# A change to a kernel

A Trainium2 kernel in raw Bass. Each change is traced through the code before it is run; then its result is given, and at the end why.

## The inputs

The reference program's inputs, by name, type and shape:

~~~text
x: float32 [16, 128, 256]
ctx_2048: float32 [16, 128, 256]
pos_BxS2: int32 [16, 128]
itok_BxS_4096_4607: int32 [16, 128]
L0_attn_wq: float32 [256, 256]
L0_attn_bq: float32 [256]
L0_attn_wk: float32 [256, 256]
L0_attn_bk: float32 [256]
L0_attn_wv: float32 [256, 256]
L0_attn_bv: float32 [256]
L0_attn_wo: float32 [256, 256]
L0_attn_bo: float32 [256]
L0_xattn_ssm_kernel: float32 [16, 256]
L0_xattn_D: float32 [16]
L0_ffn_gate_w: float32 [8, 256]
L0_ffn_w13: float32 [8, 512, 256]
L0_ffn_w2: float32 [8, 256, 256]
L0_ffn_sw1: float32 [256, 256]
L0_ffn_sw2: float32 [256, 256]
L0_ffn_sw3: float32 [256, 256]
L0_ffn_expert_bias: float32 [8]
L1_attn_Wq: float32 [256, 256]
L1_attn_Wk: float32 [256, 256]
L1_attn_Wv: float32 [256, 256]
L1_attn_Wo: float32 [256, 256]
L1_xattn_Wq: float32 [2048, 256]
L1_xattn_Wk: float32 [512, 256]
L1_xattn_Wv: float32 [512, 256]
L1_xattn_Wo: float32 [256, 2048]
L1_xattn_q_norm_w: float32 [128]
L1_xattn_k_norm_w: float32 [128]
L1_ffn_gate_w: float32 [16, 256]
L1_ffn_expert_gate_up: float32 [16, 352, 256]
L1_ffn_expert_down: float32 [16, 256, 176]
L1_ffn_shared_gate_up: float32 [1408, 256]
L1_ffn_shared_down: float32 [256, 704]
L1_ffn_shared_gate_vec: float32 [1, 256]
~~~

## The kernel

This version passes the check below. Parts that the changes do not touch are left out, as marked.

~~~python
from contextlib import ExitStack
import numpy as np
import concourse.bass as bass
from concourse import mybir
F32 = mybir.dt.float32
BF16 = mybir.dt.bfloat16
I32 = mybir.dt.int32
U32 = mybir.dt.uint32
ALU = mybir.AluOpType
ACT = mybir.ActivationFunctionType
AX = mybir.AxisListType
P = 128
NB = 16
D = 256
KC = D // P
NH = 16
LN_EPS = 1e-5
class Chain:
    def __init__(self, eng, sem, per, first=0):
        self.eng, self.sem, self.per, self.first = eng, sem, per, first
    def start(self, rnd):
        self.base, self.n = self.first + rnd * self.per, 0
    def link(self, ins):
        self.n += 1
        ins.then_inc(self.sem, 1)
        self.eng.wait_ge(self.sem, self.base + self.n)
    def end(self):
        assert self.n == self.per, (self.n, self.per)
class Loads:
    def __init__(self, nc, ctx, name, parts, room=None, behind=None):
        self.behind = behind
        self.sem = ctx.enter_context(nc.semaphore(name + "_loaded"))
# ... lines 33 to 69 left out
def periods(eng, period, first=1, last=2):
# ... lines 71 to 83 left out
def stage_semaphores(nc, ctx, prefix):
    made = []
    def sem(name):
        made.append(nc.alloc_semaphore(prefix + "_" + name))
        return made[-1]
# ... lines 89 to 95 left out
def bcast(ap, n):
    return ap.unsqueeze(2).to_broadcast([ap.shape[0], ap.shape[1], n])
# ... lines 98 to 102 left out
class ZeroRows:
    def __init__(self, nc, ctx, name, dram, rows, n):
        self.sem = ctx.enter_context(nc.semaphore(name + "_zeroed"))
        self.rows, self.n, self.total = rows, n, 16 * n
        self.dram = dram.rearrange("(n p r) d -> n p (r d)", p=P, n=n)
    def fetch(self, eng):
        for i in range(self.n):
            eng.dma_start(self.dram[i], self.rows).then_inc(self.sem, 16)
class Sorted:
    def __init__(self, sb, E, K, tiles):
        self.E, self.K, self.T = E, K, tiles
# ... lines 114 to 117 left out
        self.slot_u = sb("slot_u", [P, K, NB], U32)
# ... lines 119 to 125 left out
    def mark(self, nc, link, iota, idxf):
        E, K, four = self.E, self.K, [P, self.K, NB, self.E]
# ... lines 128 to 140 left out
    def place(self, nc, link, ps_rank, ps_count):
        E, K, cum = self.E, self.K, self.cum
# ... lines 143 to 154 left out
    def experts(self, nc, link, number):
        E, T = self.E, self.T
# ... lines 157 to 165 left out
    link(nc.vector.tensor_reduce(amax, v, AX.X, ALU.max, apply_absolute_value=True))
# ... lines 167 to 176 left out
def attention_stage(nc, g, name, w, biases, causal, to_conv, ahead, mxw=None):
    HD = D // NH
    X, ident = g["X"], g["ident"]
    with ExitStack() as ctx:
        sb = lambda n, s, dt=F32: ctx.enter_context(nc.sbuf_tensor(f"{name}_{n}", s, dt))
        sem = stage_semaphores(nc, ctx, name)
        ps = lambda n, s: ctx.enter_context(nc.psum_tensor(f"{name}_{n}", s, F32))
# ... lines 184 to 186 left out
        xs = sb("xs", [P, D])
# ... lines 188 to 195 left out
        sums = [sb(f"sums{u}", [P, NH]) for u in range(2)]
# ... lines 197 to 211 left out
        xs_in = sem("xs_in")
# ... lines 213 to 223 left out
        if mxw:
            mx_dram, mxq = mxw
# ... lines 226 to 232 left out
        with nc.Block() as block:
            @block.sync
            def _(sp):
                def row(b):
                    sp.wait_ge(xT_done, b)
                    sp.dma_start(xs[:], X[:, b, :]).then_inc(xs_in, 16)
                def weights(i, u):
                    if not isinstance(i, int):
                        sp.wait_ge(wq_ready, i - 1)
                    sp.dma_start(wv[u][:].rearrange("p n k -> p (n k)"),
                                 mx_dram[bass.ds(i, 1)].rearrange("a p k -> p (a k)")).then_inc(wv_in[u], 16)
# ... lines 244 to 260 left out
            def _(pe):
                pe.wait_ge(w.sem, w.total)
                pe.wait_ge(zeros_set, 1)
                def x_transposed(b):
                    pe.wait_ge(xs_in, 16 * b + 16)
# ... lines 266 to 285 left out
                def scores(b):
# ... lines 287 to 292 left out
                    for c in range(KC):
                        for r in range(4):
                            rows = slice(32 * r, 32 * r + 32)
# ... lines 296 to 305 left out
                def values(b, u, c):
                    if c == 0:
                        pe.wait_ge(v_in, b + 1)
                        if to_conv:
                            pe.wait_ge(nT_in, count(b - 1))
                        pe.wait_ge(y_read, b)
                    pe.wait_ge(pT_in, b * PG + 3 + c)
                    for e in range(2):
                        for t in range(4):
                            h = 8 * c + 2 * t + e
                            m = nc.tensor.matmul(ps_o[32 * t:32 * t + 32, 0, c, :], vz[u][:, h, :], probT[:, h, :],
                                                 start=e == 0, stop=e == 1)
                    if c == KC - 1:
                        m.then_inc(pv_done, 1)
# ... lines 320 to 332 left out
                def result_transposed(b, u):
                    pe.wait_ge(xn_ready, b + 1)
                    pe.wait_ge(nT_in, b)
                    pe.wait_ge(y_read, min(b + 2, NB) if isinstance(b, int) else b + 2)
# ... lines 337 to 339 left out
                def period(k, u, has):
                    if has(0):
                        scores(k)
                    if has(1):
                        x_transposed(k + 1)
                    if has(-1):
                        probs_transposed(k - 1, 0)
                        probs_transposed(k - 1, 1)
                    if has(-3) and to_conv:
                        result_transposed(k - 3, 1 - u)
                    if has(-1):
                        probs_transposed(k - 1, 2)
                        probs_transposed(k - 1, 3)
                        values(k - 1, 1 - u, 0)
                    if has(1):
                        project(k + 1)
                    if has(-1):
                        values(k - 1, 1 - u, 1)
                        sums_transposed(k - 1)
                    if has(1):
                        project_values(k + 1)
                    if has(-1):
                        output(k - 1)
# ... lines 363 to 367 left out
            def _(act):
# ... lines 369 to 407 left out
                def period(k, u, has):
                    if has(1):
                        x_in(k + 1)
                    if has(-1):
                        probs_in(k - 1, 0)
                        probs_in(k - 1, 1)
                    if has(-3) and to_conv:
                        result_in(k - 3)
                    if has(-1):
                        probs_in(k - 1, 2)
                        probs_in(k - 1, 3)
                    if has(0):
                        exps(k, u, 0)
                        exps(k, u, 1)
                    if has(1):
                        queries(k + 1)
                    if has(-1):
                        sums_in(k - 1)
                    if has(0):
                        exps(k, u, 2)
                        exps(k, u, 3)
# ... lines 429 to 432 left out
            def _(dve):
# ... lines 434 to 474 left out
                def reciprocals(b, u):
                    dve.wait_ge(p_ready, PG * b + PG)
                    dve.wait_ge(spread_ready, b)
                    nc.vector.reciprocal(rec[:], sums[u][:]).then_inc(rec_ready, 1)
# ... lines 479 to 509 left out
                def period(k, u, has):
                    quantise = mxw and (not isinstance(k, int) or 2 <= k < NB - 2)
                    if has(-1):
                        reciprocals(k - 1, 1 - u)
                    if has(0):
                        row_max(k)
                    if quantise:
                        weight_scales(k - 2, u)
                    if has(1):
                        keys(k + 1)
                    if has(-1):
                        divide(k - 1)
                    if has(1):
                        values_in(k + 1, 1 - u)
                    if quantise:
                        weights_rounded(k - 2, u)
                    if has(-1):
                        result(k - 1, 1 - u)
# ... lines 528 to 531 left out
            def _(pool):
# ... lines 533 to 537 left out
                def weights_scaled(i, u):
                    pool.wait_ge(winv_ready, i + 1)
                    nc.gpsimd.tensor_tensor(wv[u][:], wv[u][:], bcast(winv[u][:, :], BL), ALU.mult).then_inc(wscaled, 1)
                def weights_out(i, u):
                    pool.wait_ge(wrounded, i + 1)
                    nc.gpsimd.tensor_tensor(mxq[:, bass.ds(i, 1), :].rearrange("p a (n k) -> p (a n) k", k=BL), wv[u][:],
                                            bcast(wscale[u][:, :], BL), ALU.mult).then_inc(wq_ready, 1)
                def period(k, u, has):
                    quantise = mxw and (not isinstance(k, int) or 2 <= k < NB - 2)
                    if has(-1):
                        spread_reciprocals(k - 1)
                    if quantise:
                        weights_scaled(k - 2, u)
                        weights_out(k - 2, u)
                    if has(-1):
                        pool.wait_ge(ve_ready, k)
                        nc.gpsimd.tensor_tensor(rstd[:, 0:1], ve[:, 0:1], g["mhalf"][:, 0:1], ALU.pow).then_inc(rstd_ready, 1)
                periods(pool, period, *span)
def conv_stage(nc, g, w, th):
    H, I = 16, 8
    N = I * I * NB
    X, ident, QT, xT, gate = g["X"], g["ident"], g["QT"], g["xT"], w["gate"]
    with ExitStack() as ctx:
        sb = lambda n, s, dt=F32: ctx.enter_context(nc.sbuf_tensor(f"conv_{n}", s, dt))
        sem = stage_semaphores(nc, ctx, "conv")
# ... lines 563 to 582 left out
        with nc.Block() as block:
# ... lines 584 to 640 left out
            def _(act):
                act.wait_ge(w.sem, w.total)
                def head_pair(k):
                    for u in range(2):
                        h = 2 * k + u
                        act.wait_ge(y_done, count(h - 1))
                        nc.scalar.copy(toep[u][:], toeps[:, bass.ds(h, 1), :].rearrange("p a (c l) -> p (a c) l", c=2)).then_inc(toep_ready, 1)
# ... lines 648 to 687 left out
RHD = 128
MXE, MXK = 8, 2
MXTILES = 40
assert MXTILES * P >= NB * P * MXK + MXE * (P - 1) - P + 1
def mx_limits(nc, link, v, amax, least, most):
    link(nc.vector.tensor_reduce(amax, v, AX.X, ALU.max, apply_absolute_value=True))
    link(nc.vector.tensor_scalar(amax.bitcast(I32), amax.bitcast(I32), EXPONENT, None, ALU.bitwise_and))
    nc.vector.tensor_scalar(most, amax, 2.0 ** -118, 1.75, ALU.max, ALU.mult)
    return nc.vector.tensor_scalar(least, amax, 2.0 ** -118, ROUND * 2.0 ** -14, ALU.max, ALU.mult)
def mx_magic(nc, link, v, least, m):
    link(nc.vector.tensor_scalar(m.bitcast(I32), v.bitcast(I32), EXPONENT, None, ALU.bitwise_and))
    return nc.vector.scalar_tensor_tensor(m, m, ROUND, bcast(least, MXBL), ALU.mult, ALU.max)
def mx_clip(nc, link, out, v, most):
# ... lines 701 to 710 stand in the diff
    with ExitStack() as ctx:
        sb = lambda n, s, dt=F32: ctx.enter_context(nc.sbuf_tensor(f"mx_{n}", s, dt))
        bank = [ctx.enter_context(nc.psum_tensor(f"mx_bank{i}", [P, 512], F32)) for i in (0, 1, 4, 5, 6, 7)]
        bank16 = [ctx.enter_context(nc.psum_tensor(f"mx_half{i}", [P, 8, P], BF16)) for i in range(2)]
        sem = stage_semaphores(nc, ctx, "mx")
        sw13, sw2, ebias = w["sw13"], w["sw2"], w["ebias"]
        xT = g["xT"]
        acc = xT.rearrange("p b c s -> p b (c s)")
        sc, ch8 = sb("sc", [P, NB, E]), sb("ch8", [P, NB, E])
        m8, idx, idxf = sb("m8", [P, NB, 8]), sb("idx", [P, NB, 8], U32), sb("idxf", [P, NB, 8])
# ... lines 721 to 727 stand in the diff
        amax, xleast, xmost = sb("amax", [P, NX]), sb("xleast", [P, NX]), sb("xmost", [P, NX])
# ... lines 729 to 741 stand in the diff
        ps_t = bank[0][:, 0:F].rearrange("p (c s) -> p c s", c=F // P)
        ps_sy = bank[1][:, 0:D]
        ps_h = [bank[i] for i in (4, 5, 0, 1)]
# ... lines 745 to 747 left out
            sem("mask_ready"), sem("topn_ready"), sem("rank_done"), sem("slots_ready"), sem("map_ready"), sem("dve_route"))
        wt_done, wt_in, angles_in, angles_ready, trig_steps = (
            sem("wt_done"), sem("wt_in"), sem("angles_in"), sem("angles_ready"), sem("trig_steps"))
# ... lines 751 to 756 stand in the diff
            sem("hm_ready"), sem("hr_ready"), sem("hq_ready"), sem("dve_h"), sem("dve_clip"))
        qh_done, qh_in, y_done, y_in = sem("qh_done"), sem("qh_in"), sem("y_done"), sem("y_in")
        got_in = [sem(f"got_in{i}") for i in range(DEPTH)]
        sums, ve_ready, rstd_ready, x_out, dback, fence = (
            sem("sums"), sem("ve_ready"), sem("rstd_ready"), sem("x_out"), sem("dve_back"), sem("fence"))
        blocks = lambda a: a.rearrange("p t (n k) -> p (t n) k", k=MXBL)
        def groups(period, eng, lead, lag):
            def peeled(k):
                period(k // 2, k % 2, lambda i: 0 <= k + i < G)
            for k in range(-lead, 4):
                peeled(k)
            with eng.Fori(2, G // 2 - 1) as j:
                for u in range(2):
                    period(j, u, lambda i: True)
            for k in range(G - 2, G + lag):
                peeled(k)
        with nc.Block() as block:
# ... lines 774 to 779 stand in the diff
                    loads.fetch(sp)
# ... lines 781 to 795 stand in the diff
                    pe.wait_ge(wt_in, count(i - 1))
                    for t in range(WROWS):
                        for kc in range(KC):
# ... lines 799 to 827 left out
                def tokens_transposed(k):
                    u = k % 2
                    pe.wait_ge(xs_in[u], 16 * (k // 2) + 16)
# ... lines 831 to 834 left out
                    m.then_inc(xe_done, 1)
                def group_up(k, e):
                    pe.wait_ge(xe_in, k + 1)
                    for t in range(T):
                        pe.wait_ge(h_ready, count(T * (k - 1) + t + 1))
# ... lines 840 to 851 left out
                def group_down(k, e):
                    pe.wait_ge(qh_in, k + 1)
                    for t in range(T):
                        if t % 2 == 0:
                            pe.wait_ge(y_in, count(2 * (k - 1) + t // 2 + 1))
# ... lines 857 to 878 left out
                pe.wait_ge(sh_ready, FIRST)
                pe.wait_ge(acc_ready, FIRST)
                all_groups()
                pe.wait_ge(h_ready, MXTILES)
                shared_rows(FIRST, NB)
            @block.scalar
            def _(act):
# ... lines 886 to 893 left out
                def shared_silu(r):
                    act.wait_ge(up_done, r + 1)
                    act.wait_ge(sh_ready, count(r - 1))
                    nc.scalar.activation(sls[r % 2][:], ps_h[r % 2][:, 0:F], ACT.Silu).then_inc(ssilu, 1)
# ... lines 898 to 901 left out
                def weighted(i):
                    act.wait_ge(topn_ready, 1)
                    act.wait_ge(xq_ready, count(i - 1))
# ... lines 905 to 909 left out
                def period(j, u, has):
                    k = 2 * j + u
                    if has(1):
                        act.wait_ge(xe_done, k + 2)
                        if has(-1):
                            act.wait_ge(h_done, T * k)
                        nc.scalar.copy(xeT[1 - u].rearrange("p t c s -> p (t c) s"), ps_x[:]).then_inc(xe_in, 1)
                        for t in range(T):
                            act.wait_ge(h_done, T * (k + 1) + t + 1)
                            if has(0):
                                act.wait_ge(h_ready, T * k + t + 1)
                            nc.scalar.activation(sl[t][:], ps_h[t][:, 0:F], ACT.Silu).then_inc(silu_ready, 1)
                    if has(-1):
                        act.wait_ge(qh_done, k)
                        if has(-3):
                            act.wait_ge(y_done, 2 * (k - 2))
                        nc.scalar.copy(hqT[1 - u].rearrange("p t c s -> p (t c) s"), ps_q[:]).then_inc(qh_in, 1)
# ... lines 927 to 933 stand in the diff
                        weighted(i)
                    if i < FIRST:
                        shared_silu(i)
                    if i:
                        shared_in(i - 1)
                groups(period, act, 1, 1)
                for r in range(FIRST, NB + 1):
                    if r < NB:
                        shared_silu(r)
                    if r > FIRST:
# ... lines 944 to 946 left out
            def _(dve):
                ct = Chain(dve, trig_steps, 8)
                def angles(i):
                    if i == 0:
                        ct.start(0)
                        nc.vector.memset(quarter[:], float(np.pi / 2))
                        dve.wait_ge(angles_in, 32)
                        ct.link(nc.vector.tensor_copy(posf[:], pos[:]))
                        ct.link(nc.vector.tensor_tensor(sinv, bcast(posf[:, :], HF), freq[:, :].unsqueeze(1).to_broadcast([P, N, HF]), ALU.mult))
                    if i == 1:
                        ct.link(nc.vector.tensor_scalar(cosv, sinv, 1 / (2 * np.pi), None, ALU.mult))
                    if i == 2:
                        ct.link(nc.vector.tensor_scalar(cosv, cosv, NEAREST, NEAREST, ALU.add, ALU.subtract))
                    if i in (3, 4, 5):
                        ct.link(nc.vector.scalar_tensor_tensor(sinv, cosv, -TWO_PI[i - 3], sinv, ALU.mult, ALU.add))
                    if i == 6:
                        ct.link(nc.vector.tensor_scalar(sinv, sinv, 3.1415925, -3.1415925, ALU.min, ALU.max))
                    if i == 7:
                        nc.vector.scalar_tensor_tensor(cosv, sinv, -1.0, sinv, ALU.mult, ALU.max).then_inc(angles_ready, 1)
                        ct.end()
# ... lines 967 to 980 left out
                ch.link(nc.vector.tensor_tensor(order.slots.rearrange("p k b e -> p k (b e)"), order.oh.rearrange("p k b e -> p k (b e)"),
                                                sc.rearrange("p b e -> p (b e)").unsqueeze(1).to_broadcast([P, K, NB * E]), ALU.mult))
# ... lines 983 to 986 left out
                nc.vector.tensor_tensor(topn[:], top[:], den[:, :].unsqueeze(1).to_broadcast([P, K, NB]), ALU.mult).then_inc(topn_ready, 1)
                dve.wait_ge(rank_done, 1)
                order.place(nc, ch.link, ps_rank, ps_count).then_inc(slots_ready, 1)
                order.experts(nc, ch.link, g["number"]).then_inc(map_ready, 1)
                ch.end()
# ... lines 992 to 1005 stand in the diff
                    dve.wait_ge(ssilu, r + 1)
                    nc.vector.tensor_tensor(sh[r % 2][:], ps_h[r % 2][:, F:2 * F], sls[r % 2][:], ALU.mult).then_inc(sh_ready, 1)
                def accumulate(r):
                    dve.wait_ge(sy_done, r + 1)
                    nc.vector.tensor_tensor(acc[:, r, :], ps_sy, X[:, r, :], ALU.add).then_inc(acc_ready, 1)
                ch_ = Chain(dve, dh, 5)
                cc = Chain(dve, dc, 1)
# ... lines 1013 to 1018 stand in the diff
                            dve.wait_ge(silu_ready, T * k + t + 1)
                            nc.vector.tensor_tensor(hv[u][:, t, :], ps_h[t][:, F:2 * F], sl[t][:], ALU.mult).then_inc(h_ready, 1)
                        dve.wait_ge(h_ready, T * k + T)
                        ch_.start(k)
                        ch_.link(mx_limits(nc, ch_.link, blocks(hv[u]), amax[:], hleast[u][:], hmost[u][:]))
                    if has(-1):
                        cc.start(k - 1)
                        dve.wait_ge(hr_ready, k)
                        if has(-3):
                            dve.wait_ge(qh_done, k - 2)
                        mx_clip(nc, cc.link, blocks(hq[1 - u]), blocks(hv[1 - u]), hmost[1 - u][:, :]).then_inc(hq_ready, 1)
                        cc.end()
                    if has(0):
                        ch_.link(mx_magic(nc, ch_.link, blocks(hv[u]), hleast[u][:, :], blocks(hm[u])))
                        nc.vector.tensor_tensor(hv[u][:], hv[u][:], hm[u][:], ALU.add).then_inc(hm_ready, 1)
                        ch_.end()
# ... lines 1035 to 1041 stand in the diff
                    layer_norm_stats(nc, cb.link, acc[:, b, :], stats, mv[:, b, :], ve[:, b:b + 1], fence).then_inc(ve_ready, 1)
                def normalise(b):
                    dve.wait_ge(rstd_ready, b + 1)
                    nc.vector.tensor_scalar(X[:, b, :], acc[:, b, :], mv[:, b, 0:1], rstd[:, b:b + 1], ALU.subtract,
                                            ALU.mult).then_inc(x_out, 1)
                for i in range(NPAIR):
                    shared_hidden(i)
                    quantise(i)
                    if i:
# ... lines 1051 to 1062 stand in the diff
                            combine(b)
                            if b:
                                normalise(b - 1)
                        done += 2
# ... lines 1067 to 1071 left out
                cb.end()
                dve.wait_ge(x_out, NB)
            @block.gpsimd
# ... lines 1075 to 1107 stand in the diff
    with eng.Fori(0, NB // 2) as k:
        for u in range(2):
            body(2 * k + u, u)
# ... lines 1111 to 1129 left out
def cross_stage(nc, g, w, ctx_rows, cos_t, sin_t, ahead):
    H, KH, HD, HF = 16, 4, RHD, RHD // 2
    REP, NG, NT, NP_ = H // KH, KH, 2, H // 2
    EPS, SCALE = 1e-6, float(np.float32(1.0) / np.sqrt(np.float32(HD)))
    X, ident = g["X"], g["ident"]
    with ExitStack() as ctx:
        sb = lambda n, s, dt=F32: ctx.enter_context(nc.sbuf_tensor(f"x_{n}", s, dt))
        ps = lambda n, s, dt=F32: ctx.enter_context(nc.psum_tensor(f"x_{n}", s, dt))
# ... lines 1138 to 1140 left out
        xs, xT, cT = sb("xs", [P, D]), sb("xT", [P, KC, P]), sb("cT", [P, KC, P])
# ... lines 1142 to 1151 left out
        mx, nb, sums, rsum = sb("mx", [P, H]), sb("nb", [P, H]), sb("sums", [P, H]), sb("rsum", [P, H])
# ... lines 1153 to 1156 left out
        F = [ps(f"F{i}", [P, REP, P]) for i in range(4)]
# ... lines 1158 to 1162 left out
        sem = stage_semaphores(nc, ctx, "x")
# ... lines 1164 to 1168 left out
        with nc.Block() as block:
            @block.sync
            def _(sp):
                def row(b):
                    sp.wait_ge(S["xT_done"], b)
                    sp.dma_start(xs[:], X[:, b, :]).then_inc(S["xs_in"], 16)
                    sp.wait_ge(S["v_done"], 2 * b)
                    sp.dma_start(cT[:], ctx_rows[b] if isinstance(b, int) else
                                 ctx_rows[bass.ds(b, 1)].rearrange("a p c s -> p (a c) s")).then_inc(S["cT_in"], 16)
# ... lines 1178 to 1181 left out
            def _(pe):
# ... lines 1183 to 1200 left out
                def front(b, u, i):
                    if i == 0:
                        pe.wait_ge(S["xs_in"], 16 * b + 16)
# ... lines 1204 to 1243 left out
                def values(b, u, j):
                    pe.wait_ge(S["pT_in"], NP_ * b + 2 * j + 2)
                    pe.wait_ge(S["oT_in"], NG * b + j)
                    for kt in range(NT):
                        m = nc.tensor.matmul(ps_o.rearrange("p r d -> p (r d)"), v[u][:, kt, j * HD:(j + 1) * HD],
                                             pT[j % 2][:, kt].rearrange("p r s -> p (r s)"), start=kt == 0, stop=kt == NT - 1)
                    m.then_inc(S["pv_done"], 1)
# ... lines 1251 to 1276 left out
            def _(act):
                def square_queries(b, j):
                    act.wait_ge(S["q_done"], NG * b + j + 1)
                    act.wait_ge(S["q_parts"], count(NG * b + j - 1))
                    nc.scalar.activation(sqq[j % 2][:], F[QBANK[j]][:], ACT.Square).then_inc(S["qsq_ready"], 1)
                def take_queries(b, u, j):
                    act.wait_ge(S["qT_done"], NG * b + j + 1)
                    nc.scalar.copy(qT[u][:, j], F[QBANK[j]][:]).then_inc(S["qT_in"], 1)
                def front(b, u, i):
                    if i == 0:
                        act.wait_ge(S["xT_done"], b + 1)
                        act.wait_ge(S["q_done"], NG * b)
                        nc.scalar.copy(xT[:], F[0][:, 0:KC, :]).then_inc(S["xT_in"], 1)
                    if i == 1:
                        for t_ in range(NT):
                            act.wait_ge(S["k_done"], NT * b + t_ + 1)
                            act.wait_ge(S["k_parts"], count(NT * b + t_ - 1))
                            nc.scalar.activation(sqk[t_][:], F[t_][:], ACT.Square).then_inc(S["ksq_ready"], 1)
                    if i == 2:
                        act.wait_ge(S["pv_done"], count(NG * b - NG))
                        for t_ in range(NT):
                            act.wait_ge(S["v_done"], NT * b + t_ + 1)
                            nc.scalar.copy(v[u][:, t_, :], F[2 + t_].rearrange("p r d -> p (r d)")).then_inc(S["v_in"], 1)
                    if i in (3, 4, 5, 6):
                        square_queries(b, i - 3)
                    if i in (4, 5):
                        t_ = i - 4
                        act.wait_ge(S["kT_done"], NT * b + t_ + 1)
                        nc.scalar.copy(kT[u][:, :, t_, :], F[t_][:]).then_inc(S["kT_in"], 1)
# ... lines 1306 to 1345 left out
            def _(dve):
# ... lines 1347 to 1365 left out
                def keys_other(b, t_):
                    other_part(F[t_], 1 + t_, other[t_]).then_inc(S["k_parts"], 1)
# ... lines 1368 to 1378 left out
                def queries_other(b, j):
                    other_part(F[QBANK[j]], 0, other[j % 2]).then_inc(S["q_parts"], 1)
# ... lines 1381 to 1405 left out
                def normalise(b, i):
                    dve.wait_ge(S["exp_ready"], NP_ * b + i + 1)
                    nc.vector.reciprocal(rsum[:, 2 * i:2 * i + 2], sums[:, 2 * i:2 * i + 2]).then_inc(S["rsum_ready"], 1)
# ... lines 1409 to 1449 left out
            def _(pool):
# ... lines 1451 to 1455 left out
                def front(b, u, i):
# ... lines 1457 to 1465 left out
                    if i == 1:
                        cp.start(b)
                        for t_ in range(NT):
# ... lines 1469 to 1472 left out
                            nc.gpsimd.tensor_tensor(kr[t_][:], kr[t_][:], bcast(rk[t_][:, :], HD), ALU.mult).then_inc(S["k_ready"], 1)
# ... lines 1474 to 1476 left out
                    if i == 6:
                        pool.wait_ge(S["q_mean"], b + 1)
                        pool.wait_ge(S["rs_ready"], b)
                        nc.gpsimd.tensor_tensor(rq[:], ssq[:], g["mhalf"][:, 0:1].to_broadcast([P, H]), ALU.pow).then_inc(S["rq_ready"], 1)
# ... lines 1481 to 1492 left out
RE, RK = 16, 4
# ... lines 1494 to 1496 left out
TILES = (NB * P * RK + RE * (P - 1)) // P
def sparse_moe_stage(nc, g, w_sh, w_ex, zeroed, xbuf, ybuf, out):
    HID = SE * FI
    NCH, LASTK = -(-HID // P), HID % P
    FIRST = 8
    QROWS, NPAIR = 2, NB // 2
    DEPTH = 4
    X, ident = g["X"], g["ident"]
    with ExitStack() as ctx:
        sb = lambda n, s, dt=F32: ctx.enter_context(nc.sbuf_tensor(f"m_{n}", s, dt))
        bank = [ctx.enter_context(nc.psum_tensor(f"m_bank{i}", [P, 512], F32)) for i in range(8)]
        sem = stage_semaphores(nc, ctx, "m")
# ... lines 1509 to 1511 left out
        lg, mx, th, sig = sb("lg", [P, NB, RE]), sb("mx", [P, NB]), sb("th", [P, NB]), sb("sig", [P, NB])
# ... lines 1513 to 1515 left out
        expert, slot_u = order.expert, order.slot_u
        sls, hs, hTs = [sb(f"sls{u}", [P, FI]) for u in range(2)], [sb(f"hs{u}", [P, HID]) for u in range(2)], sb("hTs", [P, NCH, P])
        xs, xTt, sl, h, hT, ysb = ([sb(f"{n}{u}", shape) for u in range(2)] for n, shape in (
            ("xs", [P, D]), ("xTt", [P, KC, P]), ("sl", [P, FI]), ("h", [P, FI]), ("hT", [FH, 2, P]), ("ysb", [P, D])))
        got = [sb(f"got{i}", [P, RK, D]) for i in range(DEPTH)]
# ... lines 1521 to 1535 left out
        xs_in, y_stored = [sem(f"xs_in{u}") for u in range(2)], [sem(f"y_stored{u}") for u in range(2)]
        xT_done, xT_in, h_done, silu_ready, h_ready = sem("xT_done"), sem("xT_in"), sem("h_done"), sem("silu_ready"), sem("h_ready")
        hT_done, hT_in, y_done, y_read = sem("hT_done"), sem("hT_in"), sem("y_done"), sem("y_read")
        got_in = [sem(f"got_in{i}") for i in range(DEPTH)]
        sums = [sem(f"sums{u}") for u in range(2)]
# ... lines 1541 to 1553 left out
        with nc.Block() as block:
            @block.sync
            def _(sp):
                w_ex.fetch(sp)
                sp.wait_ge(scattered, 16 * RK * NB)
                def load(j, u, has):
                    k = 2 * j + u
                    if has(0):
                        if not isinstance(k, int) or k >= 2:
                            sp.wait_ge(xT_done, k - 1)
                        sp.dma_start(xs[u][:], xbuf[bass.ds(k * P, P), :]).then_inc(xs_in[u], 16)
                    if has(-4):
                        sp.wait_ge(y_read, k - 3)
                        sp.dma_start(ybuf[bass.ds((k - 4) * P, P), :], ysb[u][:]).then_inc(y_stored[u], 16)
# ... lines 1568 to 1573 left out
            def _(pe):
# ... lines 1575 to 1622 left out
                def tokens_transposed(k):
                    u = k % 2
                    pe.wait_ge(xs_in[u], 16 * (k // 2) + 16)
# ... lines 1626 to 1679 left out
                pe.wait_ge(acc_ready, FIRST)
                all_tiles()
                pe.wait_ge(y_read, TILES)
                shared_rows(FIRST, NB, lambda r, e: None)
            @block.scalar
            def _(act):
                for i in range(NPAIR):
                    act.wait_ge(qT_done, i + 1)
                    nc.scalar.copy(xT[:, QROWS * i:QROWS * i + QROWS], ps_q[i % 2][:]).then_inc(qT_in, 1)
                act.wait_ge(lg_ready, 1)
                nc.scalar.activation(pr[:], lg[:], ACT.Exp)
                nc.scalar.activation(th[:].unsqueeze(2), ps_l[:, :, RE:RE + 1], ACT.Tanh, scale=0.5).then_inc(exp_ready, 1)
# ... lines 1692 to 1733 left out
            def _(dve):
# ... lines 1735 to 1739 left out
                nc.vector.tensor_tensor(lg[:], ps_l[:, :, 0:RE], bcast(mx[:, :], RE), ALU.subtract).then_inc(lg_ready, 1)
# ... lines 1741 to 1757 left out
                order.place(nc, ch.link, ps_rank, ps_count).then_inc(slots_ready, 1)
                order.experts(nc, ch.link, g["number"]).then_inc(map_ready, 1)
# ... lines 1760 to 1771 left out
                def tile_period(j, u, has):
# ... lines 1773 to 1778 left out
                    if has(-1):
                        dve.wait_ge(y_done, k)
                        if has(-3):
                            dve.wait_ge(y_stored[1 - u], 16 * (j + (u - 1) // 2))
                        nc.vector.tensor_copy(ysb[1 - u][:], ps_y[1 - u]).then_inc(y_read, 1)
                cb = Chain(dve, dback, 2 * NB)
                cb.start(0)
                def combine(i):
                    dve.wait_ge(acc_ready, 2 * i + 2)
                    for u in range(2):
                        b = 2 * i + u
                        dve.wait_ge(got_in[b % DEPTH], 16 * RK * (b // DEPTH + 1))
                    for k in range(RK):
                        for u in range(2):
                            b = 2 * i + u
                            if k:
                                dve.wait_ge(sums[u], RK * i + k)
                            nc.vector.scalar_tensor_tensor(acc[:, b, :], got[b % DEPTH][:, k, :], wk[:, b, k:k + 1], acc[:, b, :],
                                                           ALU.mult, ALU.add).then_inc(sums[u], 1)
                    for u in range(2):
                        b = 2 * i + u
                        dve.wait_ge(sums[u], RK * (i + 1))
# ... lines 1801 to 1827 left out
            def _(pool):
                pool.wait_ge(slots_ready, 1)
                pool.wait_ge(zeroed.sem, zeroed.total)
# ... lines 1831 to 1834 left out
                def gather(b):
                    if b >= DEPTH:
                        pool.wait_ge(sums[b % 2], RK * ((b - DEPTH) // 2 + 1))
                    for k in range(RK):
                        nc.gpsimd.indirect_dma_start(got[b % DEPTH][:, k, :], None, ybuf,
                                                     bass.IndirectOffsetOnAxis(ap=slot_u[:, k, b:b + 1], axis=0)).then_inc(got_in[b % DEPTH], 16)
# ... lines 1841 to 1843 left out
                for u in range(2):
                    pool.wait_ge(y_stored[u], 16 * ((TILES + 1 - u) // 2))
                for b in range(DEPTH):
                    gather(b)
                for b in range(NB):
                    if b % 2 == 0 and b + DEPTH < NB:
                        gather(b + DEPTH)
                        gather(b + DEPTH + 1)
                    deviation(b)
def build(nc, t, out):
    with ExitStack() as ctx:
# ... lines 1855 to 1861 stand in the diff
        g["freq_dram"] = t["c_freq"]
# ... lines 1863 to 1872 stand in the diff
                "bqk": ([P, 2, KC], t["L0_attn_bqk"]), "bv": ([P, D], t["L0_attn_bv"].to_broadcast([P, D])),
                "bo": ([P, D], t["L0_attn_bo"].to_broadcast([P, D]))})
            taps, d_tap = (part.enter_context(nc.sbuf_tensor(n, [NH, width], F32)) for n, width in (("taps", 3 * P + 1), ("d_tap", 1)))
            taps_in, taps_ready, taps_out = (ctx.enter_context(nc.semaphore(n)) for n in ("taps_in", "taps_ready", "taps_out"))
            taps_d = nc.dram_tensor("taps_d", (NH, 3 * P + 1), F32, kind="Internal").ap()
            kern = taps_d[:, 1:2 * P + 1]
            toeplitz = bass.AP(tensor=kern.tensor, offset=kern.offset, ap=[[1, P], list(kern.ap[0]), [1, 2 * P]])
# ... lines 1880 to 1908 left out
            attention_stage(nc, g, "a0", w_a0, True, True, True, ahead=[w_conv, zero_mx, zero_moe], mxw=(t["L0_ffn_mxw"], mxq))
            conv_stage(nc, g, w_conv, th)
        tables = ctx.enter_context(ExitStack())
        cos_t = tables.enter_context(nc.sbuf_tensor("cos_t", [P, NB, 2, RHD // 2], F32))
        sin_t = tables.enter_context(nc.sbuf_tensor("sin_t", [P, NB, 2, RHD // 2], F32))
        w_a1 = Loads(nc, tables, "w_a1", {k: ([P, KC, D], t["L1_attn_" + k]) for k in ("wq", "wk", "wv", "wo")})
        first = ctx.enter_context(ExitStack())
        w_mx = Loads(nc, first, "w_mx", {
            "sw13": ([P, KC, 2 * D], t["L0_ffn_sw13"]),
# ... lines 1918 to 1924 stand in the diff
            w_sh = Loads(nc, outer, "w_sh", {
                "gate": ([P, KC, RE + 1], t["L1_ffn_gate"]),
                "gu": ([P, KC, SE, 2 * FI], t["L1_ffn_shared_gu"]), "down": ([P, -(-SE * FI // P), D], t["L1_ffn_shared_down"])},
                room)
            with ExitStack() as part:
                w_x = Loads(nc, part, "w_x", {
                    "wq": ([P, KC, 16 * RHD], t["L1_xattn_wq"]), "wk": ([P, KC, 4 * RHD], t["L1_xattn_wk"]),
                    "wv": ([P, KC, 4 * RHD], t["L1_xattn_wv"]), "wo": ([P, 16, D], t["L1_xattn_wo"]),
                    "nw": ([P, 2 * RHD], t["L1_xattn_nw"].to_broadcast([P, 2 * RHD]))})
# ... lines 1934 to 1942 left out
def kernel(**inputs):
# ... lines 1944 to 1971 left out
    h["L1_ffn_shared_gu"] = a["L1_ffn_shared_gate_up"].reshape(2, SE, FI, KC, P).transpose(4, 3, 1, 0, 2).reshape(P, KC, SE, 2 * FI)
    down = a["L1_ffn_shared_down"].T
    h["L1_ffn_shared_down"] = np.pad(down, ((0, -len(down) % P), (0, 0))).reshape(-1, P, D).transpose(1, 0, 2)
    p = np.arange(P)
    h["c_ident"] = np.eye(P, dtype=np.float32)
    h["c_half"] = np.stack([(p // 16) % 2 == 0, (p // 16) % 2 == 1], 1).astype(np.float32)
    h["c_causal"] = np.where(p[None, :] <= p[:, None], 0.0, -1e30).astype(np.float32)
    h["c_iota"] = np.broadcast_to(np.arange(NH, dtype=np.float32), (P, NH))
    freq = np.float32(1) / np.power(np.float32(10000.0), np.arange(0, RHD, 2, dtype=np.float32) / np.float32(RHD))
# ... lines 1981 to 1986 stand in the diff
    for n, v in h.items():
        v = np.ascontiguousarray(v)
        arrays["in_" + n] = v
        t[n] = nc.dram_tensor("in_" + n, v.shape, mybir.dt.from_np(v.dtype), kind="ExternalInput").ap()
    out = nc.dram_tensor("out", (NB, P, D), F32, kind="ExternalOutput").ap()
# ... lines 1992 to 1994 left out
~~~

## The check

Each version is built for the chip and then run in the instruction-level simulator with its race detector on. The run must end, and the outputs must be finite and agree with the reference within bounds. A version can fail by a data race, a semaphore race, a deadlock, NaN or inf, wrong values, a read of memory that it has not written, or a refusal by the build. The simulator fills memory that was never written with NaN and refuses most reads of bytes that still belong to an earlier tile. The race detector takes semaphore waits and drains, with what follows from them, as order. Queue order serves between TensorE's matmuls and transposes, except in the row-tile case below; on another engine it does not order a compute instruction's write after an earlier compute instruction's read, whatever the distance. It also counts as data races, when nothing orders them, two engines on one PSUM bank and 32-partition quadrant, reads included; two matmuls from different row tiles of one tiling mode into one bank and quadrant; and two Pool instructions in which different Q7 cores both read or both write the same 16 partitions, the cores being counted from each operand's start partition. A wait on an engine's compute instruction covers its earlier compute instructions. Most reads of SBUF or PSUM bytes last written under another tensor's name are refused, padding included.

## Change 1, to the kernel above

~~~diff
--- before.py
+++ after.py
@@ -701,10 +701,12 @@
     link(nc.vector.tensor_tensor(v, v, bcast(most, MXBL), ALU.min))
     return nc.vector.scalar_tensor_tensor(out, bcast(most, MXBL), -1.0, v, ALU.mult, ALU.max)
 MXBL = 32
-def sparse_mx_stage(nc, g, w, th, q, w13q, w2q, pos_dram, cos_t, sin_t, zeroed, xbuf, ybuf, ahead):
+MXW = D + 2
+MXSPARE = MXTILES * P
+def sparse_mx_stage(nc, g, w, th, q, w13q, w2q, pos_dram, cos_t, sin_t, marks_dram, zeroed, xbuf, ybuf, ahead):
     E, K, F = MXE, MXK, D
     QROWS, NPAIR = 2, NB // 2
-    FIRST, DEPTH = 8, 4
+    FIRST, DEPTH, GAP = 8, 8, 5
     T, G = 4, MXTILES // 4
     NX = QROWS * K * D // MXBL
     X, ident, ident_b = g["X"], g["ident"], g["ident_b"]
@@ -721,7 +723,9 @@
         top, den, topn = sb("top", [P, K, NB]), sb("den", [P, NB]), sb("topn", [P, K, NB])
         order = Sorted(sb, E, K, MXTILES)
         expert, slot_u = order.expert, order.slot_u
-        xq = sb("xq", [P, NB, K, D], BF16)
+        xq = sb("xq", [P, NB, K, MXW], BF16)
+        marks, place_u = sb("marks", [P, NB * K + MXTILES]), sb("place_u", [P, MXTILES], U32)
+        place, spare = marks[:, 0:NB * K].rearrange("p (b k) -> p b k", k=K), marks[:, NB * K:]
         HF, N = RHD // 2, NB * 2
         pos, posf, freq, quarter = sb("pos", [P, N], I32), sb("posf", [P, N]), sb("freq", [P, HF]), sb("quarter", [P, 1])
         cosv, sinv = (a.rearrange("p b t f -> p (b t) f") for a in (cos_t, sin_t))
@@ -729,13 +733,13 @@
         sls, sh = ([sb(f"{n}{u}", [P, F]) for u in range(2)] for n in ("sls", "sh"))
         shT = sb("shT", [P, F // P, P])
         xs, xeT, hq, hqT = ([sb(f"{n}{u}", shape, BF16) for u in range(2)] for n, shape in (
-            ("xs", [P, T, D]), ("xeT", [P, T, KC, P]), ("hq", [P, T, F]), ("hqT", [P, T, F // P, P])))
+            ("xs", [P, T, MXW]), ("xeT", [P, T, KC, P]), ("hq", [P, T, F]), ("hqT", [P, T, F // P, P])))
         sl = [sb(f"sl{u}", [P, F]) for u in range(T)]
         hv, hm, ysb = ([sb(f"{n}{u}", [P, T, D]) for u in range(2)] for n in ("hv", "hm", "ysb"))
         xv = [hv[u].rearrange("p (r k) d -> p r k d", r=QROWS) for u in range(2)]
         xm = hm[0].rearrange("p (r k) d -> p r k d", r=QROWS)
         hleast, hmost = ([sb(f"{n}{u}", [P, NX]) for u in range(2)] for n in ("hleast", "hmost"))
-        got = [sb(f"got{i}", [P, K, D]) for i in range(DEPTH)]
+        got = [a[:, K * i:K * (i + 1), :] for a in hv + hm for i in range(T // K)]
         stats, mv, ve, rstd = sb("stats", [P, 6]), sb("mv", [P, NB, 2]), sb("ve", [P, NB]), sb("rstd", [P, NB])
         ps_rank = bank[3][:, 0:NB * E].rearrange("p (b e) -> p b e", e=E)
         ps_count = bank[2][:, 0:E]
@@ -751,6 +755,7 @@
         xv_ready, xq_ready, dx, scattered = sem("xv_ready"), sem("xq_ready"), sem("dve_x"), sem("scattered")
         up_done, ssilu, sh_ready, sT_done, sT_in, sy_done, acc_ready = (
             sem("up_done"), sem("ssilu"), sem("sh_ready"), sem("sT_done"), sem("sT_in"), sem("sy_done"), sem("acc_ready"))
+        marks_in, marked, place_ready = sem("marks_in"), sem("marked"), sem("place_ready")
         xs_in, y_stored = [sem(f"xs_in{u}") for u in range(2)], [sem(f"y_stored{u}") for u in range(2)]
         xe_done, xe_in, h_done, silu_ready, h_ready = sem("xe_done"), sem("xe_in"), sem("h_done"), sem("silu_ready"), sem("h_ready")
         hm_ready, hr_ready, hq_ready, dh, dc = (
@@ -774,6 +779,7 @@
             @block.sync
             def _(sp):
                 w.fetch(sp)
+                sp.dma_start(marks[:], marks_dram).then_inc(marks_in, 16)
                 sp.dma_start(pos[:], pos_dram).then_inc(angles_in, 16)
                 sp.dma_start(freq[:], g["freq_dram"]).then_inc(angles_in, 16)
                 for loads in ahead:
@@ -781,15 +787,20 @@
                 sp.wait_ge(scattered, 16 * K * NB)
                 def period(j, u, has):
                     k = 2 * j + u
-                    if has(0):
-                        if not isinstance(k, int) or k >= 2:
-                            sp.wait_ge(xe_done, k - 1)
-                        sp.dma_start(xs[u][:], xbuf[bass.ds(k * T * P, T * P), :].rearrange("(t p) d -> p t d", p=P)).then_inc(xs_in[u], 16)
-                    if has(-3):
-                        sp.wait_ge(y_in, 2 * (k - 2))
-                        sp.dma_start(ybuf[bass.ds((k - 3) * T * P, T * P), :].rearrange("(t p) d -> p t d", p=P),
-                                     ysb[1 - u][:]).then_inc(y_stored[1 - u], 16)
-                groups(period, sp, 0, 3)
+                    if not isinstance(k, int) or k >= 2:
+                        sp.wait_ge(xe_done, k - 1)
+                        sp.wait_ge(place_ready, k - 1)
+                    sp.dma_start(xs[u][:], xbuf[bass.ds(k * T * P, T * P), :].rearrange("(t p) d -> p t d", p=P)).then_inc(xs_in[u], 16)
+                def values(b):
+                    sp.dma_start(got[b % DEPTH][:], ybuf[MXSPARE + b * P * K:MXSPARE + (b + 1) * P * K, :].rearrange(
+                        "(p k) d -> p k d", k=K)).then_inc(got_in[b % DEPTH], 16)
+                groups(period, sp, 0, 0)
+                for u in range(2):
+                    sp.wait_ge(y_stored[u], 16 * T * (G // 2))
+                for b in range(NB):
+                    if b >= DEPTH:
+                        sp.wait_ge(sums, K * (b - DEPTH + 1))
+                    values(b)
             @block.tensor
             def _(pe):
                 def weights_transposed(i):
@@ -927,7 +938,7 @@
                         for i in range(2):
                             act.wait_ge(y_done, 2 * (k - 1) + i + 1)
                             if i == 0 and has(-3):
-                                act.wait_ge(y_stored[1 - u], 16 * (j + (u - 1) // 2))
+                                act.wait_ge(y_stored[1 - u], 16 * T * (j + (u - 1) // 2))
                             nc.scalar.copy(ysb[1 - u][:, 2 * i:2 * i + 2, :], ps_y[i]).then_inc(y_in, 1)
                 for i in range(NPAIR + 1):
                     if i < NPAIR:
@@ -992,14 +1003,16 @@
                 cx = Chain(dve, dx, 8)
                 def quantise(i):
                     v, m = (a.rearrange("p r k (n j) -> p (r k n) j", j=MXBL) for a in (xv[i % 2], xm))
-                    q = xq[:, QROWS * i:QROWS * i + QROWS].rearrange("p r k (n j) -> p (r k n) j", j=MXBL)
+                    most = xmost.rearrange("p (a n) -> p a n", n=D // MXBL).unsqueeze(3).to_broadcast([P, QROWS * K, D // MXBL, MXBL])
                     cx.start(i)
                     dve.wait_ge(xv_ready, i + 1)
                     cx.link(mx_limits(nc, cx.link, v, amax[:], xleast[:], xmost[:]))
                     cx.link(mx_magic(nc, cx.link, v, xleast[:, :], m))
                     cx.link(nc.vector.tensor_tensor(v, v, m, ALU.add))
                     cx.link(nc.vector.tensor_tensor(v, v, m, ALU.subtract))
-                    mx_clip(nc, cx.link, q, v, xmost[:, :]).then_inc(xq_ready, 1)
+                    cx.link(nc.vector.tensor_tensor(v, v, bcast(xmost[:, :], MXBL), ALU.min))
+                    nc.vector.scalar_tensor_tensor(xq[:, QROWS * i:QROWS * i + QROWS, :, 0:D].rearrange("p r k (n j) -> p (r k) n j", j=MXBL), most, -1.0,
+                                                   xv[i % 2].rearrange("p r k (n j) -> p (r k) n j", j=MXBL), ALU.mult, ALU.max).then_inc(xq_ready, 1)
                     cx.end()
                 def shared_hidden(r):
                     dve.wait_ge(sT_done, count(r - 1))
@@ -1013,6 +1026,10 @@
                 def period(j, u, has):
                     k = 2 * j + u
                     if has(0):
+                        dve.wait_ge(marks_in, 16)
+                        dve.wait_ge(xs_in[u], 16 * j + 16)
+                        nc.vector.tensor_tensor(place_u[:, bass.ds(k * T, T)].unsqueeze(2), xs[u][:, :, D:MXW].bitcast(F32),
+                                                spare[:, bass.ds(k * T, T)].unsqueeze(2), ALU.max).then_inc(place_ready, 1)
                         if has(-2):
                             dve.wait_ge(hq_ready, k - 1)
                         for t in range(T):
@@ -1035,7 +1052,7 @@
                 cb = Chain(dve, dback, 2 * NB)
                 def combine(b):
                     dve.wait_ge(acc_ready, b + 1)
-                    dve.wait_ge(got_in[b % DEPTH], 16 * K * (b // DEPTH + 1))
+                    dve.wait_ge(got_in[b % DEPTH], 16 * (b // DEPTH + 1))
                     for k in range(K):
                         nc.vector.tensor_tensor(acc[:, b, :], acc[:, b, :], got[b % DEPTH][:, k, :], ALU.add).then_inc(sums, 1)
                         dve.wait_ge(sums, K * b + k + 1)
@@ -1051,12 +1068,15 @@
                         accumulate(i - 1)
                 accumulate(FIRST - 1)
                 dve.wait_ge(xq_ready, NPAIR)
+                for i in range(GAP):
+                    angles(i)
                 groups(period, dve, 0, 1)
                 cb.start(0)
                 done = 0
                 for r in range(FIRST, NB):
                     shared_hidden(r)
-                    angles(r - FIRST)
+                    if r - FIRST + GAP < 8:
+                        angles(r - FIRST + GAP)
                     if r > FIRST:
                         accumulate(r - 1)
                         for b in range(done, done + 2):
@@ -1075,33 +1095,30 @@
             def _(pool):
                 pool.wait_ge(slots_ready, 1)
                 pool.wait_ge(zeroed.sem, zeroed.total)
+                pool.wait_ge(marks_in, 16)
+                nc.gpsimd.tensor_copy(xq[:, :, :, D:MXW].bitcast(F32), place.unsqueeze(3)).then_inc(marked, 1)
+                pool.wait_ge(marked, 1)
                 for b in range(NB):
                     if b % QROWS == 0:
                         pool.wait_ge(xq_ready, b // QROWS + 1)
                     for k in range(K):
                         nc.gpsimd.indirect_dma_start(xbuf, bass.IndirectOffsetOnAxis(ap=slot_u[:, k, b:b + 1], axis=0),
                                                      xq[:, b, k, :], None).then_inc(scattered, 16)
-                def period(j, u, has):
-                    k = 2 * j + u
-                    if has(0):
+                for k in range(G + 1):
+                    if k < G:
                         pool.wait_ge(hm_ready, k + 1)
-                        nc.gpsimd.tensor_tensor(hv[u][:], hv[u][:], hm[u][:], ALU.subtract).then_inc(hr_ready, 1)
-                groups(period, pool, 0, 0)
-                def gather(b):
-                    if b >= DEPTH:
-                        pool.wait_ge(sums, K * (b - DEPTH + 1))
-                    for k in range(K):
-                        nc.gpsimd.indirect_dma_start(got[b % DEPTH][:, k, :], None, ybuf,
-                                                     bass.IndirectOffsetOnAxis(ap=slot_u[:, k, b:b + 1], axis=0)).then_inc(got_in[b % DEPTH], 16)
-                for u in range(2):
-                    pool.wait_ge(y_stored[u], 16 * (G // 2))
-                for b in range(DEPTH):
-                    gather(b)
+                        nc.gpsimd.tensor_tensor(hv[k % 2][:], hv[k % 2][:], hm[k % 2][:], ALU.subtract).then_inc(hr_ready, 1)
+                    if k:
+                        pool.wait_ge(place_ready, k)
+                        for t in range(T):
+                            if t % 2 == 0:
+                                pool.wait_ge(y_in, 2 * (k - 1) + t // 2 + 1)
+                            n = T * (k - 1) + t
+                            nc.gpsimd.indirect_dma_start(ybuf, bass.IndirectOffsetOnAxis(ap=place_u[:, n:n + 1], axis=0),
+                                                         ysb[1 - k % 2][:, t, :], None).then_inc(y_stored[1 - k % 2], 16)
                 for b in range(NB):
                     pool.wait_ge(ve_ready, b + 1)
                     nc.gpsimd.tensor_tensor(rstd[:, b:b + 1], ve[:, b:b + 1], g["mhalf"][:, 0:1], ALU.pow).then_inc(rstd_ready, 1)
-                    if b + DEPTH < NB:
-                        gather(b + DEPTH)
 def nothing(b, u):
     pass
 def each_pair(eng, body):
@@ -1855,7 +1872,7 @@
         g = {}
         sb = lambda n, s, dt=F32: ctx.enter_context(nc.sbuf_tensor(n, s, dt))
         for n, s in (("X", [P, NB, D]), ("ident", [P, P]), ("half", [P, 2]), ("causal", [P, P]), ("mhalf", [P, 1]), ("iota", [P, NH]),
-                     ("tri", [P, P]), ("number", [P, TILES]), ("zero", [P, 4 * D])):
+                     ("tri", [P, P]), ("number", [P, TILES]), ("zero", [P, 4 * MXW])):
             g[n] = sb(n, s)
         for n in ("ident_b", "tri_b", "ones_b"):
             g[n] = sb(n, [P, P], BF16)
@@ -1863,10 +1880,10 @@
         started, stored = ctx.enter_context(nc.semaphore("started")), ctx.enter_context(nc.semaphore("stored"))
         mxq = sb("mxq", [P, WG, WROWS * D], BF16)
         g["xT"], th = sb("xT", [P, NB, KC, P]), sb("th", [P, NB, MXE])
-        scratch = {n: nc.dram_tensor(n, (rows * P, D), dt, kind="Internal").ap() for n, rows, dt in (
-            ("mx_in", MXTILES, BF16), ("mx_out", MXTILES, F32), ("moe_in", TILES + 1, F32), ("moe_out", TILES, F32))}
+        scratch = {n: nc.dram_tensor(n, (rows * P, width), dt, kind="Internal").ap() for n, rows, width, dt in (
+            ("mx_in", MXTILES, MXW, BF16), ("mx_out", MXTILES + MXK * NB, D, F32), ("moe_in", TILES + 1, D, F32), ("moe_out", TILES, D, F32))}
         zero_mx = ZeroRows(nc, ctx, "mx", scratch["mx_in"], g["zero"][:].bitcast(BF16), MXTILES // 8)
-        zero_moe = ZeroRows(nc, ctx, "moe", scratch["moe_in"], g["zero"][:], (TILES + 1) // 4)
+        zero_moe = ZeroRows(nc, ctx, "moe", scratch["moe_in"], g["zero"][:, 0:4 * D], (TILES + 1) // 4)
         with ExitStack() as part:
             w_a0 = Loads(nc, part, "w_a0", {
                 **{k: ([P, KC, D], t["L0_attn_" + k]) for k in ("wq", "wk", "wv", "wo")},
@@ -1918,7 +1935,7 @@
             "sw2": ([P, KC, D], t["L0_ffn_sw2"]), "ebias": ([P, 8], t["L0_ffn_ebias"].to_broadcast([P, 8]))})
         w13q = first.enter_context(nc.sbuf_tensor("w13q", [P, 8, KC, 2 * D], BF16))
         w2q = first.enter_context(nc.sbuf_tensor("w2q", [P, 8, KC, D], BF16))
-        sparse_mx_stage(nc, g, w_mx, th, mxq, w13q, w2q, t["pos"], cos_t, sin_t, zero_mx, scratch["mx_in"], scratch["mx_out"], ahead=[w_a1])
+        sparse_mx_stage(nc, g, w_mx, th, mxq, w13q, w2q, t["pos"], cos_t, sin_t, t["c_mxmarks"], zero_mx, scratch["mx_in"], scratch["mx_out"], ahead=[w_a1])
         first.close()
         with ExitStack() as outer:
             room = Room(mxq.rearrange("p g k -> p (g k)").bitcast(F32))
@@ -1981,6 +1998,8 @@
     h["c_freq"] = np.broadcast_to(freq.astype(np.float32), (P, RHD // 2))
     h["c_tri"] = np.triu(np.ones((P, P), np.float32), 1)
     h["c_number"] = np.broadcast_to(np.arange(TILES, dtype=np.float32), (P, TILES))
+    h["c_mxmarks"] = np.concatenate([(MXSPARE + MXK * (np.arange(NB)[None, :, None] * P + p[:, None, None]) + np.arange(MXK)).reshape(P, -1),
+                                     np.arange(MXTILES)[None, :] * P + p[:, None]], 1).astype(np.float32)
     h["c_mhalf"] = np.full((P, 1), -0.5, np.float32)
     nc = _bacc.Bacc("TRN2", target_bir_lowering=False, num_devices=1)
     arrays, t = {}, {}
~~~

### Trace

1. Hunks in order.
 - Stage header: `MXW = D + 2` = 258, `MXSPARE` = 5120, DEPTH 4→8, GAP 5, new argument `marks_dram`.
 - `xq` rows widen to 258. New: `marks` [P,72], `place_u` [P,40] U32.
 - `xs` widens. `got` becomes views of `hv` and `hm`.
 - Semaphores `marks_in`, `marked`, `place_ready` are added.
 - SP fetches marks, loads groups, and reads `ybuf` linearly instead of storing to it.
 - ACT's `y_stored` wait is scaled by T.
 - DVE: `quantise` has its clip written out, `period` makes `place_u`, and the `got_in` count changes. `angles` moves.
 - Pool writes marks into `xq` and scatters `ysb` into `ybuf`; its gathers go.
 - Build: `zero` is 4*258 wide, scratch shapes change, and `c_mxmarks` is added.

2. Marks array. `NB*K + MXTILES` = 32+40 = 72. The host part is (P,16,2) reshaped to 32 columns, joined with (P,40). Row (p,b,k) holds 5120 + 2*(128b+p)+k, at most 5120+4095 = 9215. `mx_out` has 40+32 = 72 tiles, or 9216 rows, so the top index fits. These integers are exact in fp32.

3. Marks into `xq`. `xq[:, :, :, D:MXW].bitcast(F32)`: a row is 516 bytes and the offset is 512, both multiples of 4, giving [P,16,2,1]. `place.unsqueeze(3)` has the same shape. Both are SBUF, legal for Pool. Pool waits `marks_in` 16 first, and `marked` 1 before the scatters. DVE writes only columns 0:256, so the bytes are disjoint.

4. Are all columns of `xbuf` written? `ZeroRows`: 5120 rows, n=5, p=128, r=8, so r*d = 2064 bf16. `g["zero"]` is 1032 fp32 = 2064 bf16, which matches. The moe zeroing is cut to 4*D, also its old size. The fill of `g["zero"]` is in lines left out. Padding rows therefore carry mark 0.0.

5. `quantise` links: `mx_limits` 2+1, `mx_magic` 1+1, add, subtract, min: 8, equal to `Chain(dve, dx, 8)`. NX = 2*2*256/32 = 32. `most` is [P,4,8,32] with a zero last step. The output merges (r k) because r steps 2*258 and k steps 258, giving [P,4,8,32]. The input has the same shape. Is a pattern with three free dims legal? The Trainium skill's SBUF page gives an operand step/count pairs in a 4-D layout, and its Vector page names a layout of three 3-D patterns. Some risk stays with the builder.

6. SP loads. `groups(period, sp, 0, 0)` runs k = 0..3, then j=2,3 for 4..7, then 8 and 9; dropping `has` is harmless. At k=2 the waits are `xe_done` 1 and `place_ready` 1: group 0 has left `xs[0]` for both readers. At k=9 they are 8 and 8, covering group 7. Thus `xs_in[u]` at `16 * j + 16` cannot be met by a later load, since that load itself waits on this reader.

7. `place_u`. Input `xs[u][:, :, D:MXW].bitcast(F32)` is [P,4,1], `spare` slice [P,4,1], output [P,4,1]. Slot row n*128+p is what `"(t p) d -> p t d"` gives partition p, tile n, and `spare` holds the same number. A real row gets its mark (≥5120, above any spare value of at most 5119) and padding gets its own slot. All indices are distinct, which matters as the Trainium skill's DMA page warns that repeated scatter indices lose writes.

8. Pool loop. k=0: subtract only. k=1: `hm_ready` 2, subtract group 1, `place_ready` 1, `y_in` 1 and 2, scatter `ysb[0]` into `y_stored[0]`. k=10: scatter of group 9 from `ysb[1]`, `y_in` 19 and 20, `place_ready` 10. Per parity 5 groups × 4 DMAs × 16 = 320 = `16 * T * (G // 2)`.

9. ACT reuse of `ysb`. For u=0, j=2 (k=4) it writes group 3 and needs group 1: the wait is 64*(2-1) = 64 on `y_stored[1]`, group 1's full total. For u=1, j=2 (k=5) it writes group 4 and needs groups 0 and 2: 128 on `y_stored[0]`. The next scatter on that semaphore follows the `y_in` raised after this wait, so no partial increments of a later DMA can fill the count.

10. Can the new Pool order close a cycle? Pool at loop k-1 holds on `y_in` of group k-2. That needs `hq_ready` for k-2, issued in DVE period k-1 before `hm_ready` of k-1, which Pool has already seen. ACT's copy follows Silu of group k, which needs `xs` of group k, thus `place_ready` k-1 from DVE period k-2: past. It also needs `h_ready` of group k-1, raised early in DVE period k-1. The older `y_stored` needed is group k-4, from Pool loop k-3. No cycle in printed lines; PE's period order is left out, but even a transposition two groups ahead needs only the start of DVE's current period.

11. `got` over `hv`, `hm`: 4 tensors × T//K = 2 gives 8 views = DEPTH. The first overwrite follows both `y_stored` totals. The last users are Pool's subtract, then DVE's clip of group 9, `hq_ready`, PE, `qh_in`, `y_done`, `y_in`, scatter, `y_stored[1]`; each link is a wait. `xm` in `hm[0]` ended before `dve.wait_ge(xq_ready, NPAIR)`. The tail of DVE writes neither tensor. Names stay `hv`/`hm`, so no foreign-name read arises.

12. `values(b)`: rows 5120+256b+2p+k land in got[p,k], matching step 2, and every such row was scattered once. b=8 waits `sums` 2, both reads of b=0. b=15 waits 16, after b=7. DVE waits 16 for b<8, then 32, with one DMA each: consistent.

13. `angles`: 0..4 ahead of groups, then r=8,9,10 give 5,6,7; links total 2+1+1+3+1 = 8. `angles_in` is fed at SP's start. ACT's use of `angles_ready` is left out, but it only comes earlier.

14. Space: `got` frees 8192 bytes against about 640 added within the stage; `zero` adds 32 bytes globally. PE's slicing of wider `xs` is in lines left out.

15. Weighing: no fault found. The riskiest access is the DMA into `got` over `hv`/`hm`, closed by `sp.wait_ge(y_stored[u], 16 * T * (G // 2))`. Residual doubt lies with operand forms at build time, the hidden slices and PE order. The forecast is that the check passes.

Verdict before the run: it passes the check (chance of passing: 80 in 100).

### Result

The version passed the check. It also gave the right result on a Trainium2 chip.

## Why change 1 passed

A near version deadlocked:

~~~text
DeadlockException: Deadlock detected!
simulate(): machine quiescent with 24 timeline(s) still parked — deadlock:
  core 0 I-2593: parked on SemWait { wait: SyncWait { sync_type: semaphore, id: 162, ant_name: Some("mx_sums"), wait_mode: sem_ge_imm, wait_value: Some(2), wait_reg: None }, receive_overhead_ns: 0 }
  core 0 I-4251: parked on SemWait { wait: SyncWait { sync_type: semaphore, id: 128, ant_name: Some("mx_sh_ready"), wait_mode: sem_ge_imm, wait_value: Some(11), wait_reg: None }, receive_overhead_ns: 29 }
[cut]
~~~

From that version to this one:

~~~diff
--- before.py
+++ after.py
@@ -1053,5 +1053,5 @@
                 def combine(b):
                     dve.wait_ge(acc_ready, b + 1)
-                    dve.wait_ge(got_in[b % DEPTH], 16 * K * (b // DEPTH + 1))
+                    dve.wait_ge(got_in[b % DEPTH], 16 * (b // DEPTH + 1))
                     for k in range(K):
                         nc.vector.tensor_tensor(acc[:, b, :], acc[:, b, :], got[b % DEPTH][:, k, :], ALU.add).then_inc(sums, 1)
~~~

The easiest place to break is the handover into `got`. The gathers are gone. `values(b)` now issues one linear DMA per row block, so `got_in[b % DEPTH]` rises by 16 per visit, where two gathers (K = 2) used to give 32. The line that keeps this right is `dve.wait_ge(got_in[b % DEPTH], 16 * (b // DEPTH + 1))`: 16 for b < 8, 32 afterwards.

The near version kept `16 * K`. Its `combine(0)` asks for 32 on `got_in[0]` after only 16 has been sent. The second load into that slot is b = 8, and SP holds it at `sp.wait_ge(sums, K * (b - DEPTH + 1))`, that is, 2. `sums` rises only after `combine(0)` passes its wait. The message shows `mx_sums` parked at 2, which matches SP. `mx_sh_ready` parked at 11 fits DVE stopping after `shared_hidden(9)`, with ten increments made. The DVE wait is likely in the cut part.

The deciding rule comes from the code: a `wait_ge` may ask for no more than its producers can send without the waiter's own progress, and here for no less than the full count of the load it guards. The Trainium skill's DMA page supplies the 16 per DMA.

The other risk is `got` aliasing `hv` and `hm`. SP first waits for 16 * 4 * 5 = 320 on each `y_stored`, which follows the last use of both tensors.

The trace in hindsight. The forecast was right. Step 12 decided it: one DMA per visit, DVE waits of 16 then 32, SP waits of 2 at b = 8 and 16 at b = 15. Step 11 rightly closed the aliasing with the `y_stored` totals. Steps 4 (fill of `g["zero"]`), 10 (PE order), 13 (use of `angles_ready`) and 14 (PE slicing of `xs`) leaned on left-out lines, and step 5 left the form with three free dims open. The result settles these for this kernel only: the build took these operands, the order did not deadlock and the values agreed, in the simulator and on the chip.

To carry over. When several gathers per slot become one DMA, recount every wait on that slot's semaphore from the number of DMAs now issued, and check whether the next DMA on it waits for the very consumer.
